# A change to a kernel

A Trainium2 kernel in Tile for eight cores. Each change is traced through the code before it is run; then its result is given, and at the end why.

## The inputs

From the reference program:

~~~python
kernel_name = 'mk_adj_preln_d1_adj_r2_cf4238'
_drawn_inputs = setup_float32
def setup_float32(seed: int=0):
    np.random.seed(seed)
    _w = jnp.asarray
    def _rec_inputs():
        import jax
        import jax.numpy as jnp
        _gk = jax.random.key(0)
        x = -0.0002037 + 1 * jax.random.normal(jax.random.fold_in(_gk, 1), (5000, 128), jnp.float32)
        _a = jax.random.bernoulli(jax.random.fold_in(_gk, 2), 0.0004, (5000, 5000))
        _a = jnp.logical_or(_a, jnp.swapaxes(_a, -1, -2))
        _a = jnp.logical_or(_a, jnp.eye(5000, dtype=bool))
        _af = _a.astype(jnp.float32)
        adj = _af
        return (x, adj)
    x, adj = _rec_inputs()
    def _L0_gnn_setup():
        import jax, jax.numpy as jnp
        import numpy as np
        N = 5000
        F = 128
        C = 16
        AL = 0.1
        EPS = 1e-12
        key = jax.random.key(0)
        k1, k2, k3, k4 = jax.random.split(key, 4)
        A = (jax.random.uniform(k1, (N, N)) > 0.99).astype(jnp.float32)
        x = jax.random.normal(k2, (N, F), dtype=jnp.float32)
        h0 = jax.random.normal(k3, (N, F), dtype=jnp.float32)
        labels = jax.random.randint(k4, (N,), 0, C)
        y = jax.nn.one_hot(labels, C, dtype=jnp.float32)
        return {'input': x, 'A': A, 'h0': h0, 'y': y}
    _L0_gnn_all = _L0_gnn_setup()
    _L0_gnn_in = {k: v for k, v in _L0_gnn_all.items() if k in ('h0', 'y')}
    del _L0_gnn_all
    return {'x': x, 'adj': adj, 'L0_gnn_h0': _L0_gnn_in['h0'], 'L0_gnn_y': _L0_gnn_in['y']}
def setup_float32(seed=0):
    import zlib
    import numpy as np
    out = dict(_drawn_inputs(seed))
    spreads = {}
    factors = {}
    for name, (base, spread) in spreads.items():
        noise = np.random.default_rng([zlib.crc32(name.encode()), seed]).standard_normal(out[name].shape)
        drawn = base * np.exp(spread * noise) if base else spread * noise
        out[name] = jnp.asarray(drawn.astype(out[name].dtype))
    for name, factor in factors.items():
        out[name] = (out[name] * factor).astype(out[name].dtype)
    return out
def setup_inputs():
    return {k: jnp.asarray(v).astype(jnp.bfloat16) for k, v in setup_float32(0).items()}
~~~

## The kernel

This version passes the check below.

~~~python
import concourse.bass as bass
import concourse.tile as tile
from concourse import mybir
from concourse.masks import make_identity
from concourse.replica_groups import (
    get_dma_mask_from_physical,
    logical_to_physical_core_id,
)
from concourse.libnrt import PhysicalAddress
BF = mybir.dt.bfloat16
F32 = mybir.dt.float32
U16 = mybir.dt.uint16
ALU = mybir.AluOpType
ACTF = mybir.ActivationFunctionType
ENG = mybir.EngineType
NC = 8
R = 625
B = 125
NB = 5
T = 40
F = 128
N = 5000
AL = 0.1
EPS_L1 = 1e-12
EPS_LN = 1e-5
SHARD = ("core_a", "core_b", "hbm")
GROUPS = (([0, 1], [8] * 5), ([2, 3], [8] * 5), ([4], [16, 16, 8]))
YE = 5
EARLY = 2
def input_shard_spec():
    return {
        "x": (SHARD, None),
        "adj": (SHARD, None),
        "L0_gnn_h0": (SHARD, None),
    }
def tile_cols(t, wid):
    r, q = divmod(t, 5)
    if q == 4:
        c = R * r + 500
        return c, c + wid, 1
    c = R * r + 250 * (q // 2) + q % 2
    return c, c + 2 * wid - 1, 2
def kernel(tc, ins, outs):
    nc = tc.nc
    x, adj, h0, y = ins["x"], ins["adj"], ins["L0_gnn_h0"], ins["L0_gnn_y"]
    out = outs[0]
    groups = [list(range(NC))]
    with (
        tc.tile_pool(name="sb", bufs=1) as sb,
        tc.tile_pool(name="gs", bufs=3) as gs,
        tc.tile_pool(name="vs", bufs=7) as vs,
        tc.tile_pool(name="wk", bufs=3) as wk,
        tc.tile_pool(name="psa", bufs=1, space=bass.MemoryType.PSUM) as psa,
        tc.tile_pool(name="psg", bufs=5, space=bass.MemoryType.PSUM) as psg,
        tc.tile_pool(name="pso", bufs=1, space=bass.MemoryType.PSUM) as pso,
        tc.manual_schedule(
            engines={ENG.PE, ENG.DVE, ENG.Activation, ENG.SP, ENG.Pool}
        ),
    ):
        def rows(d, g):
            return d[g * 250 : min(R, (g + 1) * 250)].rearrange("(p b) c -> p b c", p=B)
        def rows01(d):
            return d[0:500].rearrange("(v p e) c -> p v (e c)", v=2, e=2)
        steps = []
        for g, (_, nts) in enumerate(GROUPS):
            t0 = 0
            for nt in nts:
                steps.append((g, t0, nt))
                t0 += nt
        last = len(steps) - 1
        xs = sb.tile([B, NB, F], BF, name="xs")
        nc.sync.dma_start(
            out=xs[:, 0:4].rearrange("p (v e) f -> p v (e f)", v=2), in_=rows01(x)
        )
        nc.scalar.dma_start(out=xs[:, 4:5], in_=rows(x, 2))
        pid = nc.sync.partition_id()
        yn = sb.tile([B, NC, NB, 16], BF, name="yn")
        yr = y[:, :].rearrange("(r i) c -> r i c", r=NC)
        def load_y(eng, r0, r1):
            for v in range(2):
                eng.dma_start(
                    out=yn[:, r0:r1, 2 * v : 2 * v + 2].rearrange("p r e c -> p r (e c)"),
                    in_=yr[r0:r1, 250 * v : 250 * v + 250].rearrange(
                        "r (p e) c -> p r (e c)", e=2
                    ),
                )
            eng.dma_start(
                out=yn[:, r0:r1, 4], in_=yr[r0:r1, 500:R].rearrange("r p c -> p r c")
            )
        load_y(nc.scalar, 0, YE)
        yo = sb.tile([B, NB, 16], BF, name="yo")
        ym = y[bass.ds(pid * R, R), :]
        nc.sync.dma_start(out=yo[:, 0:2], in_=rows(ym, 0))
        A = [
            [sb.tile([B, N], BF, name=f"A{b}") for b in bl] for bl, _ in GROUPS
        ]
        def cols_upto(step):
            _, t0, nt = step
            if t0 + nt == T:
                return N
            return max(tile_cols(t, 128)[1] for t in range(t0 + nt))
        def load_a(c):
            g, t0, nt = steps[c]
            c0 = 0 if t0 == 0 else cols_upto(steps[c - 1])
            c1 = cols_upto(steps[c])
            for bi, a in enumerate(A[g]):
                nc.sync.dma_start(out=a[:, c0:c1], in_=rows(adj, g)[:, bi, c0:c1])
        load_a(0)
        for c in range(1, EARLY):
            load_a(c)
        ident = sb.tile([128, 128], BF, name="ident")
        make_identity(nc, ident[:])
        epsb = sb.tile([B, 1], F32, name="epsb")
        nc.vector.memset(epsb[:], EPS_LN)
        yz = sb.tile([128, 2, NB, 128], BF, name="yz")
        nc.vector.memset(yz[:], 0.0)
        yop = sb.tile([B, NB, 2, 32], BF, name="yop")
        nc.vector.memset(yop[:], 0.0)
        ones = sb.tile([B, 32], BF, name="ones")
        nc.vector.memset(ones[:], 1.0)
        sel = sb.tile([128, 1], F32, name="sel")
        nc.vector.memset(sel[:], 1.0 / 32.0)
        P = psa.tile([128, 2, 1024], BF, name="P")
        nc.vector.memset(P[:, 1].bitcast(F32), 0.0)
        sd = sb.tile([B, NB], F32, name="sd")
        nc.scalar.activation(sd[:, 0:1], epsb[:], ACTF.Sqrt)
        junk = psg.tile([128, 512], F32, name="g")
        def warm(k):
            for _ in range(k):
                nc.tensor.matmul(
                    junk[:],
                    lhsT=yz[:, 0, 0, :],
                    rhs=yz[:, 0, 0:4, :].rearrange("p b w -> p (b w)"),
                    start=True,
                    stop=True,
                )
        yT = sb.tile([128, 5, B], BF, name="yT")
        yf = yn[:].rearrange("p r q c -> p (r q c)")
        def make_yt(m0, m1):
            pt = psg.tile([128, 1024], BF, name="g")
            for m in range(m0, m1):
                nc.tensor.transpose(
                    pt[:, m * 128 : m * 128 + B],
                    yf[:, 128 * m : 128 * m + 128],
                    ident[:B, :B],
                )
            nc.scalar.copy(
                yT[:, m0:m1],
                pt[:, m0 * 128 : m1 * 128].rearrange("p (u w) -> p u w", w=128)[:, :, 0:B],
            )
        def make_yz(b0, b1):
            for e in range(2):
                nc.gpsimd.tensor_copy(
                    yop[:, b0:b1, e, 16 * e : 16 * e + 16], yo[:, b0:b1]
                )
            pt = psg.tile([128, 1024], BF, name="g")
            for e in range(2):
                for b in range(b0, b1):
                    for k in range(4):
                        s = e * (b1 - b0) + b - b0
                        nc.tensor.matmul(
                            pt[32 * k : 32 * k + 32, s * 128 : s * 128 + B],
                            lhsT=yop[:, b, e, :],
                            rhs=ident[:B, :B],
                            is_transpose=True,
                            start=True,
                            stop=True,
                            tile_position=(0, 32 * k),
                        )
            nc.scalar.copy(
                yz[:, :, b0:b1, 0:B],
                pt[:, 0 : 2 * (b1 - b0) * 128].rearrange(
                    "p (e b w) -> p e b w", e=2, w=128
                )[:, :, :, 0:B],
            )
        hall = sb.tile([B, NC, NB * F], BF, name="hall")
        with tc.collective(replica_groups=groups, shared_outs=[hall[:]], sems=1) as cc:
            st = sb.tile([B, NB, nc.vector.BN_STATS_DIM], F32, name="st")
            mv = sb.tile([B, NB, nc.vector.BN_AGGR_DIM], F32, name="mv")
            for q in range(NB):
                nc.vector.bn_stats(st[:, q, :], xs[:, q, :])
            for q in range(NB):
                nc.vector.bn_aggr(mv[:, q, :], st[:, q, :])
            rstd = sb.tile([B, NB], F32, name="rstd")
            nmr = sb.tile([B, NB], F32, name="nmr")
            nc.scalar.activation(sd[:], mv[:, :, 1], ACTF.Sqrt, bias=epsb[:])
            warm(6)
            make_yt(0, 3)
            make_yz(0, 2)
            warm(3)
            nc.vector.reciprocal(rstd[:], sd[:])
            nc.vector.scalar_tensor_tensor(
                nmr[:], mv[:, :, 0], -1.0, rstd[:], ALU.mult, ALU.mult
            )
            hl = sb.tile([B, NB * F], BF, name="hl")
            lt = sb.tile([B, 3, F], F32, name="lt")
            for q in range(2):
                nc.scalar.activation(
                    hl[:, q * F : (q + 1) * F],
                    xs[:, q, :],
                    ACTF.Relu,
                    bias=nmr[:, q : q + 1],
                    scale=rstd[:, q : q + 1],
                )
            for q in range(2, NB):
                eng = nc.gpsimd if q == 2 else nc.vector
                eng.tensor_scalar(
                    lt[:, q - 2], xs[:, q, :], mv[:, q, 0:1], mv[:, q, 0:1], ALU.max, ALU.subtract
                )
                eng.tensor_scalar(
                    hl[:, q * F : (q + 1) * F], lt[:, q - 2], rstd[:, q : q + 1], None, ALU.mult
                )
            inc = cc.remote_dma_broadcast_einops(
                hall[:], hl[:], remote_sem=cc.sems[0], repeat="R p f -> S p R f"
            )
            cc.wait_inc(cc.sems[0], inc, acquire=[hall[:]])
        nc.sync.dma_start(out=yn[0:1, YE, 0, 0:10], in_=nmr[0:1, :].bitcast(BF))
        load_y(nc.sync, YE, NC)
        for c in range(EARLY, 5):
            load_a(c)
        for g in (1, 2):
            nc.sync.dma_start(out=yo[:, 2 * g : min(NB, 2 * g + 2)], in_=rows(ym, g))
        hs = sb.tile([B, NB, F], BF, name="hs")
        nc.sync.dma_start(
            out=hs[:, 0:4].rearrange("p (v e) f -> p v (e f)", v=2), in_=rows01(h0)
        )
        nc.sync.dma_start(out=hs[:, 4:5], in_=rows(h0, 2))
        for c in range(5, last + 1):
            load_a(c)
        own = [sb.tile([B, len(bl), F], BF, name=f"own{g}") for g, (bl, _) in enumerate(GROUPS)]
        recv = [
            sb.tile([B, NC, len(bl), F], BF, name=f"recv{g}")
            for g, (bl, _) in enumerate(GROUPS)
        ]
        xh = sb.tile([B, NB, F], F32, name="xh")
        M = [
            sb.tile([B, T, len(bl), 128], BF, name=f"M{g}") for g, (bl, _) in enumerate(GROUPS)
        ]
        acc = [pso.tile([128, 512], F32, name="acc")] * 2
        ac0 = (0, 0, 0)
        Gs = {}
        Vs = {}
        def stage_g(c, dve=False):
            g, t0, nt = steps[c]
            bl = GROUPS[g][0]
            n = len(bl)
            w = n * 128
            G = gs.tile([B, nt, w], BF, name="G")
            Gs[c] = G
            gp = [psg.tile([B, 512], F32, name="g") for _ in range(4)]
            for mm in range(nt // 8):
                for e in range(2):
                    for k in range(4):
                        i = 2 * mm + e
                        nc.tensor.matmul(
                            gp[k][:, i * w : (i + 1) * w],
                            lhsT=yT[32 * k : 32 * k + 32, t0 // 8 + mm, :],
                            rhs=yz[32 * k : 32 * k + 32, e, bl[0] : bl[0] + n, :],
                            start=True,
                            stop=True,
                            tile_position=(32 * k, 0),
                        )
            gv = G[:].rearrange("p (m k e) w -> p k m (e w)", k=4, e=2)
            for k in range(4):
                cp = nc.vector.tensor_copy if dve and k % 2 else nc.scalar.copy
                cp(
                    gv[:, k],
                    gp[k][:, 0 : nt // 4 * w].rearrange("p (m ew) -> p m ew", ew=2 * w),
                )
        def stage_t(c):
            g, t0, nt = steps[c]
            n = len(GROUPS[g][0])
            for tt in range(nt):
                t = t0 + tt
                wid = 128 if t < T - 1 else B
                ca, cb, cs = tile_cols(t, wid)
                for bi in range(n):
                    sl = (tt * n + bi) * 64
                    for h in range(2):
                        p0, p1 = (0, 64) if h == 0 else (64, B)
                        nc.tensor.matmul(
                            P[:wid, h, sl : sl + p1 - p0],
                            lhsT=A[g][bi][p0:p1, ca:cb:cs],
                            rhs=ident[p0:p1, p0:p1],
                            is_transpose=True,
                            start=True,
                            stop=True,
                            tile_position=(64 * h, 0),
                        )
            ns = nt * n
            m = M[g][:, t0 : t0 + nt]
            nc.vector.tensor_tensor(
                m.rearrange("p t b (h w) -> p (t b) h w", h=2),
                P[:B, :, 0 : ns * 64].rearrange("p h (s w) -> p s h w", w=64),
                Gs[c][:].rearrange("p t (b h w) -> p (t b) h w", h=2, w=64),
                ALU.mult,
            )
            V = vs.tile([B, ns * 128], BF, name="V")
            Vs[c] = V
            nc.vector.tensor_scalar(
                V[:].bitcast(U16),
                m.rearrange("p t b w -> p (t b w)").bitcast(U16),
                0x7FFF,
                None,
                ALU.bitwise_and,
            )
        def stage_ones(cs):
            n = len(GROUPS[steps[cs[0]][0]][0])
            w = n * 128
            aS = psg.tile([128, 512], F32, name="g")
            for c in cs:
                for t in range(steps[c][2]):
                    nc.tensor.matmul(
                        aS[32 * (t % 4) : 32 * (t % 4) + 32, 0:w],
                        lhsT=ones[:],
                        rhs=Vs[c][:, t * w : (t + 1) * w],
                        start=c == cs[0] and t < 4,
                        stop=c == cs[-1] and t >= steps[c][2] - 4,
                        tile_position=(0, 32 * (t % 4)),
                    )
            S = wk.tile([128, 256], F32, name="S")
            nc.scalar.copy(S[:, 0:w], aS[:, 0:w])
            return S
        def stage_main(c, part=None):
            g, t0, nt = steps[c]
            n = len(GROUPS[g][0])
            lo, hi = {None: (0, nt), 0: (0, nt // 2), 1: (nt // 2, nt)}[part]
            if g == 2 and t0 == 0:
                acc.append(psg.tile([128, 512], F32, name="g"))
            for t in range(t0 + lo, t0 + hi):
                for bi in range(n):
                    a0 = ac0[g] + bi * F
                    nc.tensor.matmul(
                        acc[g][:, a0 : a0 + F],
                        lhsT=M[g][:, t, bi, :],
                        rhs=hall[:, t // 5, (t % 5) * F : (t % 5 + 1) * F],
                        start=t == 0 and bi == 0,
                        stop=t == T - 1 and bi == n - 1,
                    )
        def scales(g, S):
            n = len(GROUPS[g][0])
            l1 = psg.tile([128, 512], F32, name="g")
            for bi in range(n):
                nc.tensor.matmul(
                    l1[:, bi : bi + 1],
                    lhsT=S[:, bi * 128 : bi * 128 + 128],
                    rhs=sel[:],
                    start=True,
                    stop=True,
                )
            r = wk.tile([B, 2], F32, name="r")
            nc.vector.tensor_scalar(
                r[:, 0:n], l1[:B, 0:n], EPS_L1, 1.0 / (1.0 - AL), ALU.max, ALU.mult
            )
            r2 = wk.tile([B, 2], F32, name="r2")
            nc.vector.reciprocal(r2[:, 0:n], r[:, 0:n])
            return r2
        def finish(g, r2):
            for bi, b in enumerate(GROUPS[g][0]):
                nc.vector.scalar_tensor_tensor(
                    own[g][:, bi, :],
                    acc[g][:B, ac0[g] + bi * F : ac0[g] + bi * F + F],
                    r2[:, bi : bi + 1],
                    xh[:, b, :],
                    ALU.mult,
                    ALU.add,
                )
        def store(g):
            o = out[:, :].rearrange("(r i) f -> r i f", r=NC)[
                :, g * 250 : min(R, g * 250 + 250), :
            ].rearrange("r (p b) f -> p r b f", p=B)
            nc.sync.dma_start(out=o[:, 0], in_=own[g][:])
            nc.sync.dma_start(out=o[:, 1:NC], in_=recv[g][:, 1:NC])
        def gather():
            shared = [t[:] for t in recv]
            with tc.collective(
                replica_groups=groups, shared_outs=shared, sems=len(recv)
            ) as cc:
                for arm in tc.SwitchCoreId([ENG.Pool, ENG.SP], n=128):
                    rank = arm.logical % NC
                    root = arm.logical - rank
                    dst = PhysicalAddress.from_phys(logical_to_physical_core_id(root))
                    mask_from = lambda lg: get_dma_mask_from_physical(
                        logical_to_physical_core_id(lg), logical_to_physical_core_id(root)
                    )
                    if rank == 0:
                        cc.wait_entry_barrier(synchronizes=shared)
                        total = sum(
                            bin(mask_from(root + i)).count("1") for i in range(1, NC)
                        )
                        for g, sem in enumerate(cc.sems):
                            cc.wait_inc(sem, total, acquire=[recv[g][:]])
                            store(g)
                    else:
                        for g, sem in enumerate(cc.sems):
                            cc.remote_dma(
                                recv[g][:, rank],
                                own[g][:],
                                remote_sem=sem,
                                pid=dst.pnc,
                                routing_id=arm.pa.rid,
                                dma_engine_mask=mask_from(arm.logical),
                            )
        stage_g(0, dve=True)
        stage_t(0)
        stage_g(1)
        warm(3)
        stage_t(1)
        stage_g(2)
        warm(3)
        stage_main(0)
        first = 0
        todo = None
        for c in range(2, last + 1):
            if c == 2:
                make_yt(3, 5)
            if c == 4:
                make_yz(2, 5)
            if c == 5:
                nc.gpsimd.tensor_scalar(xh[:], hs[:], AL, None, ALU.mult)
                nc.gpsimd.tensor_tensor(xh[:], xh[:], xs[:], ALU.add)
            if c < last:
                stage_g(c + 1)
            if todo is not None:
                finish(todo[0], scales(*todo))
                todo = None
            stage_t(c)
            pg = steps[c - 1][0]
            if steps[c][0] != pg:
                todo = pg, stage_ones(range(first, c))
                first = c
            stage_main(c - 1)
            if todo is not None and pg == 0:
                held = wk.tile([B, 256], F32, name="held")
                nc.scalar.copy(held[:], acc[0][:B, 0:256])
                acc[0] = held
        S = stage_ones(range(first, last + 1))
        stage_main(last, 0)
        r2 = scales(2, S)
        stage_main(last, 1)
        finish(2, r2)
        gather()
~~~

## The check

Each version is built for the chip and then run in the instruction-level simulator with its race detector on. The run must end, and the outputs must be finite and agree with the reference within bounds. A version can fail by a data race, a semaphore race, a deadlock, NaN or inf, wrong values, a read of memory that it has not written, or a refusal by the build. The simulator fills memory that was never written with NaN and refuses most reads of bytes that still belong to an earlier tile. Tile gives a tile its slot at its first write; tiles of one tag take their slots in the order in which the code first writes them, while other ready work may be reordered; a deadlock over slots is found when the kernel is built.

## Change 1, to the kernel above

~~~diff
--- before.py
+++ after.py
@@ -90,7 +90,8 @@
         load_y(nc.scalar, 0, YE)
         yo = sb.tile([B, NB, 16], BF, name="yo")
         ym = y[bass.ds(pid * R, R), :]
-        nc.sync.dma_start(out=yo[:, 0:2], in_=rows(ym, 0))
+        for g in range(3):
+            nc.sync.dma_start(out=yo[:, 2 * g : min(NB, 2 * g + 2)], in_=rows(ym, g))
         A = [
             [sb.tile([B, N], BF, name=f"A{b}") for b in bl] for bl, _ in GROUPS
         ]
@@ -184,7 +185,7 @@
             rstd = sb.tile([B, NB], F32, name="rstd")
             nmr = sb.tile([B, NB], F32, name="nmr")
             nc.scalar.activation(sd[:], mv[:, :, 1], ACTF.Sqrt, bias=epsb[:])
-            warm(6)
+            warm(8)
             make_yt(0, 3)
             make_yz(0, 2)
             warm(3)
@@ -218,8 +219,6 @@
         load_y(nc.sync, YE, NC)
         for c in range(EARLY, 5):
             load_a(c)
-        for g in (1, 2):
-            nc.sync.dma_start(out=yo[:, 2 * g : min(NB, 2 * g + 2)], in_=rows(ym, g))
         hs = sb.tile([B, NB, F], BF, name="hs")
         nc.sync.dma_start(
             out=hs[:, 0:4].rearrange("p (v e) f -> p v (e f)", v=2), in_=rows01(h0)
@@ -365,6 +364,16 @@
                     ALU.mult,
                     ALU.add,
                 )
+        def finish_held(g, r2, held):
+            for bi, b in enumerate(GROUPS[g][0]):
+                nc.gpsimd.scalar_tensor_tensor(
+                    own[g][:, bi, :],
+                    held[:, bi, :],
+                    r2[:, bi : bi + 1],
+                    xh[:, b, :],
+                    ALU.mult,
+                    ALU.add,
+                )
         def store(g):
             o = out[:, :].rearrange("(r i) f -> r i f", r=NC)[
                 :, g * 250 : min(R, g * 250 + 250), :
@@ -406,6 +415,7 @@
         stage_g(1)
         warm(3)
         stage_t(1)
+        make_yz(2, 5)
         stage_g(2)
         warm(3)
         stage_main(0)
@@ -415,14 +425,12 @@
             if c == 2:
                 make_yt(3, 5)
             if c == 4:
-                make_yz(2, 5)
-            if c == 5:
                 nc.gpsimd.tensor_scalar(xh[:], hs[:], AL, None, ALU.mult)
                 nc.gpsimd.tensor_tensor(xh[:], xh[:], xs[:], ALU.add)
             if c < last:
                 stage_g(c + 1)
             if todo is not None:
-                finish(todo[0], scales(*todo))
+                finish_held(todo[0], scales(*todo), held)
                 todo = None
             stage_t(c)
             pg = steps[c - 1][0]
@@ -430,10 +438,11 @@
                 todo = pg, stage_ones(range(first, c))
                 first = c
             stage_main(c - 1)
-            if todo is not None and pg == 0:
-                held = wk.tile([B, 256], F32, name="held")
-                nc.scalar.copy(held[:], acc[0][:B, 0:256])
-                acc[0] = held
+            if todo is not None:
+                held = wk.tile([B, 2, F], F32, name="held")
+                nc.scalar.copy(
+                    held[:].rearrange("p b f -> p (b f)"), acc[pg][:B, 0:256]
+                )
         S = stage_ones(range(first, last + 1))
         stage_main(last, 0)
         r2 = scales(2, S)
~~~

### Trace

1. Hunks in order.
   - `yo`: three loads on `nc.sync` ahead of `load_a(0)`, and the later pair for groups 1 and 2 removed.
   - `warm(6)` becomes `warm(8)`: two more matmuls into `junk` (psg tag `g`).
   - New `finish_held`: `nc.gpsimd.scalar_tensor_tensor` over `held`, `r2`, `xh` into `own[g]`.
   - `make_yz(2, 5)` moves from `c == 4` to between `stage_t(1)` and `stage_g(2)`: it touches `yop`, `yz` blocks 2..4 and one `g` tile.
   - The two `xh` operations move from `c == 5` to `c == 4`.
   - The loop calls `finish_held` in place of `finish`.
   - `held` becomes `[B, 2, F]`, is made for both groups, and `acc[0] = held` disappears.

2. `yo` loads. For g = 0, 1, 2 the outputs are `yo[:, 0:2]`, `yo[:, 2:4]` and `yo[:, 4:5]`. `rows(ym, g)` covers rows 0..249, 250..499 and 500..624, giving shapes [125,2,16], [125,2,16] and [125,1,16]. The targets are disjoint and together cover all five blocks. `ym` is defined on the line above. The readers are the Pool copies `yop[...] <- yo[:, b0:b1]`, and Tile makes them wait on the loads. The removed lines carried no wait for anything else; the `nmr` DMA that stands before `load_y(nc.sync, YE, NC)` remains.

3. `warm(8)`: two more single-matmul groups with `start=True` into the one `junk` bank, on the same engine and before the same successors. Nothing new is read.

4. Early `make_yz(2, 5)`, indices. `s = e*3 + b-2` runs 0..5, so the last transpose ends at column 5*128+125 = 765 of 1024 bf16. The copy reads 6*128 = 768 columns split as e=2, b=3, w=128 and keeps 0:125. The pad columns are neither read nor needed, because `yz` was memset to zero. Each matmul uses row tile 0 and column tiles 0, 32, 64, 96, so the row-tile collision in one bank does not arise.

5. Question: does `warm(3)` after `stage_g(2)` now clash with `yz`? `warm` reads `yz[:, 0, 0:4, :]`, and `make_yz(2, 5)` writes blocks 2..4. The warm after `stage_g(1)` precedes the write, so the ACT copy waits for those matmuls, which stand earlier in PE order. The warm after `stage_g(2)` follows it and gets a read-after-write wait. Tile tracks both through `yz`. The data go only into `junk`, which nothing reads.

6. Question: can the extra `g` tile at this point deadlock the five slots? `junk` stays live until the warm before `stage_main(0)`, so four slots serve the rest. `stage_g(1)` takes four and its four ACT copies free them; its `G` is the second of three `gs` slots. Then `pt` takes one. `stage_g(2)` needs all four `gp` before its first copy, because the loop order is mm, e, k. So its last `gp` waits for `pt` to be released by `nc.scalar.copy(yz...)`. That copy precedes the `stage_g(2)` copies in ACT order and needs the 24 transposes and the earlier `warm` matmuls, all of which precede `stage_g(2)` on PE. Those transposes need `yop`, from Pool.

7. Pool side of that chain. If the broadcast and its wait sit on Pool, the copies into `yop` stand behind them. The engine of `cc.wait_inc` is not printed. On either placement the broadcast needs `hl`, which rests on `xs`, the statistics and `rstd`, all issued before and free of any need for `stage_g(2)`. Every core can therefore send before it reaches this point. The result is at most a stall of PE on the collective, a cost that `stage_main(0)` would soon meet anyway, and no cycle.

8. Data readiness of `yz`: `stage_g(2)`, (3) and (4) are group 0 and read blocks 0..1. `stage_g(5)`, issued at c = 4, reads blocks 2..3 and `stage_g(10)` reads block 4. All come after the moved writer. `make_yt(3, 5)` still precedes `stage_g(3)`, whose t0 = 24 needs m = 3.

9. `xh` at c = 4: inputs `hs` and `xs` are loaded on queues before the loop, and the sole consumers are `finish_held` at c = 6 and 11 and `finish(2)`. Waiting for `hs` on Pool earlier holds back no Pool work that `hs` depends on.

10. The loop by hand. Steps 0..4 are group 0, 5..9 group 1, 10..12 group 2.
    - c = 5: `todo = (0, S)`, `stage_main(4)` ends the group, then `held` copies `acc[0][:B, 0:256]`.
    - c = 6: `finish_held(0, ..., held)`, then `stage_main(5)` starts group 1 in the same bank. `acc[0]` and `acc[1]` are one tile, so its `start=True` write must follow the ACT read, and Tile's access history gives that wait. The Trainium skill's PSUM page says the opening matmul clears the bank's bits and overwrites, which suits the reuse.
    - c = 10: `stage_main(9)`, then `held` copies `acc[1]`.
    - c = 11: `finish_held(1, ...)`, then `stage_main(10)` appends; `acc` has length 2, so the new tile is index 2.

    Is `held` ever unbound? `todo` is non-None at the call only after the same trip bound `held`. The tail `finish(2, r2)` uses `acc[2]`. The dropped `acc[0] = held` has no reader left, since `finish` is no longer called for group 0.

11. Slots and space: `held` is 2*128*4 = 1024 bytes per partition, exactly as `[B, 256]` was, with three `wk` slots and two instances. Each `r2` also fits its three slots. In PSUM, 2 + 5 + 1 = 8 banks are unchanged.

12. Legality of `nc.gpsimd.scalar_tensor_tensor`. The operands are `held[:, bi, :]`, `r2[:, bi:bi+1]` and `xh[:, b, :]`, all fp32 in SBUF, with bf16 `own` in SBUF, all [125, 128] or [125, 1] starting at partition 0. The skill's PSUM page bars Pool from PSUM; moving through `held` respects that. GpSimd already runs `tensor_scalar` with pointer scalars and `tensor_tensor` here. Whether this fused form is accepted on Pool, the Trainium skill does not say, so a residual build risk stays open.

13. `own` is now written by Pool for groups 0 and 1, then read by `cc.remote_dma` or by the SP stores. The GPSIMD page warns that consecutive Pool instructions do not order its cores. The remote DMA is an access of `own[g]` in Tile's history and so gets a completion dependency, just as `hl` block 2, written by Pool, is read by the broadcast. `finish_held` reading Pool-written `xh` stays on the same partitions, hence the same cores, and Tile tracks `xh`, so that read gets a read-after-write wait. Values are the same product and sum in fp32 as before.

14. Weighing: orders, slots and indices close. The riskiest new access is Pool's read of `held`, closed by `nc.scalar.copy(held[:]...)` out of `acc[pg]` before it. The open doubt is a build refusal of the Pool instruction, for which no printed line gives grounds. The forecast is that the version passes.

Verdict before the run: it passes the check (chance of passing: 76 in 100).

### Result

The version was refused by the build.

~~~text
ValueError: I-784: Engine Pool is invalid for TensorScalarPtr instruction. Must be DVE. A scalar_tensor_tensor runs only on the Vector engine (DVE), and the compiler refuses the program. Use nc.vector.scalar_tensor_tensor
~~~

## Trying a fix

Step 12 left this doubt open. I-784 names TensorScalarPtr on Pool, must be DVE: the `nc.gpsimd.scalar_tensor_tensor` that `finish_held` adds, the only such call on Pool. A repair must supply forms Pool already runs, `tensor_scalar` and `tensor_tensor`, so the work stays off the Vector engine.

~~~diff
--- before.py
+++ after.py
@@ -367,11 +367,9 @@
         def finish_held(g, r2, held):
             for bi, b in enumerate(GROUPS[g][0]):
-                nc.gpsimd.scalar_tensor_tensor(
-                    own[g][:, bi, :],
-                    held[:, bi, :],
-                    r2[:, bi : bi + 1],
-                    xh[:, b, :],
-                    ALU.mult,
-                    ALU.add,
+                nc.gpsimd.tensor_scalar(
+                    held[:, bi, :], held[:, bi, :], r2[:, bi : bi + 1], None, ALU.mult
+                )
+                nc.gpsimd.tensor_tensor(
+                    own[g][:, bi, :], held[:, bi, :], xh[:, b, :], ALU.add
                 )
         def store(g):
~~~

Both forms stand in the passing kernel on Pool, with a pointer scalar and with an in-place output. The product stays fp32 in `held`, which nothing else reads afterwards, and only the sum is rounded to bf16. All operands start at partition 0 in SBUF, so no core crosses partitions and no space is added. The build stopped before any run, so the early `make_yz` or the `held` copy could still hide a fault; the trace closes both, and passing is likely. Chance of passing: 88 in 100.

The patched version passed the check.

The run confirms that the build takes both Pool instructions and that the change as a whole passes with them; it was not run on a chip. The patch cures the fault and adds no order beyond the data dependency of the sum on the product. It gives up the single fused instruction: each block now takes two, with `held` overwritten. No other place needs mending. No run tested the moved `make_yz(2, 5)` or `xh` hunks alone.

## Why change 1 failed

The engine alone decides: a `scalar_tensor_tensor` runs only on the Vector engine, a rule that comes from the build's message. Spaces, shapes and start partitions play no part. Before the change these lines were protected by `finish`, which issues the fused form on `nc.vector`, while the compute put on Pool by name keeps to `tensor_scalar`, `tensor_tensor` and `tensor_copy`.

On a chip. The build refuses this version, so no program exists and nothing reaches a chip.

The trace in hindsight. Step 12 raised the right question and left it unsettled. It set beside the fused form the kernel's Pool `tensor_scalar` and `tensor_tensor`, as though two allowed forms made the third likely. Step 14 then said "no printed line gives grounds" and forecast a pass.

The printed code held a hint: every earlier `scalar_tensor_tensor`, for `nmr` and in `finish`, is on `nc.vector`, while the `xh` pair, a product with a scalar and then a sum, is written as two operations on Pool. That is a pattern, not a proof; the rule itself is stated by the message.

Step 7 left the engine of `cc.wait_inc` open. By default it executes nothing and holds no engine, so the copies into `yop`, which do not touch `hall`, do not stand behind that wait, and the supposed stall of PE does not arise from that line.

Step 13's ordering claim was not reached by the refused build. The patched version keeps the Pool writes to `own` for groups 0 and 1 and passed with the race detector on, which agrees with that claim.

To carry over. When a change moves a fused call such as `scalar_tensor_tensor` from Vector to Pool, check that this very instruction is allowed on Pool; that Pool takes `tensor_scalar` and `tensor_tensor` does not show it.
